# A change to a kernel

A Trainium2 kernel in raw Bass. Each change is traced through the code before it is run; then its result is given, and at the end why.

## The inputs

From the reference program:

~~~python
kernel_name = 'mk_lm_tower_d1_tok_ids256_r4_a9478b'
~~~

The reference program's inputs, by name, type and shape:

~~~text
x: int32 [128, 128]
L0_tok_emb_table: float32 [25001, 64]
L0_tok_geo_table: float32 [25001, 64]
L0_tok_visit_table: float32 [25001, 24]
L0_tok_w_item: float32 [64, 64]
L0_tok_b_item: float32 [64]
L0_tok_w_geo: float32 [64, 64]
L0_tok_b_geo: float32 [64]
L0_tok_w_visit: float32 [24, 64]
L0_tok_b_visit: float32 [64]
L0_tok_w_fuse: float32 [192, 64]
L0_tok_b_fuse: float32 [64]
L0_tok_ln_gamma: float32 [64]
L0_tok_ln_beta: float32 [64]
L0_attn_Wq: float32 [64, 64]
L0_attn_bq: float32 [64]
L0_attn_Wk: float32 [64, 64]
L0_attn_bk: float32 [64]
L0_attn_Wv: float32 [64, 64]
L0_attn_bv: float32 [64]
L0_attn_Wo: float32 [64, 64]
L0_attn_bo: float32 [64]
L0_ffn_attention_mask: float32 [8, 1, 1, 1024]
L0_ffn_wr: float32 [64, 1]
L0_ffn_br: float32 [1]
L0_ffn_w1: float32 [64, 256]
L0_ffn_b1: float32 [256]
L0_ffn_w2: float32 [256, 64]
L0_ffn_b2: float32 [64]
~~~

## The kernel

This version passes the check below. Parts that the changes do not touch are left out, as marked.

~~~python
from contextlib import ExitStack
import concourse.bass as bass
from concourse import mybir
F32 = mybir.dt.float32
F32R = mybir.dt.float32r
BF16 = mybir.dt.bfloat16
I32 = mybir.dt.int32
ALU = mybir.AluOpType
ACT = mybir.ActivationFunctionType
AX = mybir.AxisListType.X
P = 128
D = 64
VD = 24
FEAT = 2 * D + VD
HEADS = 4
HD = D // HEADS
HID = 4 * D
GB = 4
NG = P // GB
GT = GB * P
KEEP = P // 2 - 1
LN_EPS = 1e-5
SCALE = HD ** -0.5
# ... lines 24 to 26 left out
PARTS = ((0, TAIL), (TAIL, P))
DVE_SUMS = ((0, 16), (16, 8), (24, 16), (40, 8), (48, 8), (56, 8), (TAIL, 8), (P - GB, GB))
POOL_SUMS = ((64, 8), (72, 8), (80, 8), (88, 8), (96, 8), (104, 8), (TAIL + 8, 4))
ACT_SCALES = (2, 5)
# ... lines 31 to 37 stand in the diff
    ("b_ig", 1), ("b_vi", 1), ("b_fu", 1), ("b_q", 1), ("b_k", 1), ("b_1", 2), ("lo_row", 1),
]
COL, _at = {}, 0
for _n, _c in _COLS:
# ... lines 42 to 48 stand in the diff
            return ctx.enter_context(nc.sbuf_tensor(name, shape, dt))
        def sem(name):
# ... lines 51 to 61 stand in the diff
        ident_bf = sb("ident_bf", [P, P], BF16)
        ones_r = sb("ones_r", [P, P], F32R)
        g_tenth = sb("g_tenth", [P, D])
        b_tenth = sb("b_tenth", [P, D])
        bq_lo = sb("bq_lo", [P, 1])
# ... lines 67 to 69 left out
        R = sb("R", [P, P, D])
        Y = sb("Y", [P, P, D])
        W = sb("W", [P, P])
        idx = [sb(f"idx{p}", [P, GB], I32) for p in range(2)]
        G = [sb(f"G{p}", [P, GB, FEAT]) for p in range(2)]
        gv = sb("gv", [P, GB, VD])
        ig_in = sb("ig_in", [P, GT])
        vi_in = sb("vi_in", [P, P])
        cat = sb("cat", [P, GT])
# ... lines 79 to 82 left out
        rs1, rs2, rs3 = (sb(f"rs{n}", [P, GB]) for n in (1, 2, 3))
        minus_half = sb("minus_half", [P, GB])
        t1 = sb("t1", [P, GB, D])
# ... lines 86 to 93 stand in the diff
        k_pair = [sb(f"k_pair{p}", [P, 2, GT], F32R) for p in range(2)]
        k_bd = sb("k_bd", [P, GB, HEADS, P], F32R)
        k_hi = [sb(f"k_hi{p}", [P, GT], F32R) for p in range(2)]
        k_lo = [sb(f"k_lo{p}", [P, GT], F32R) for p in range(2)]
        V = [sb(f"V{p}", [P, GB, HEADS, HD + 1]) for p in range(2)]
        neg_max = sb("neg_max", [P, P])
        max_t = sb("max_t", [GB * HEADS, P], F32R)
        max_row = sb("max_row", [P, GB, HEADS * P], F32R)
        prob = sb("prob", [P, GB, HEADS, P])
        rsum = sb("rsum", [P, GB, HEADS])
# ... lines 104 to 111 stand in the diff
        left = sb("left", [P, P])
        top = sb("top", [P, 8])
        over = sb("over", [P, P])
        equal = sb("equal", [P, P])
        order = sb("order", [P, P])
# ... lines 117 to 123 stand in the diff
        zeros_ready = sem("zeros_ready")
        bd_zeros_ready = sem("bd_zeros_ready")
        ids_ready = sem("ids_ready")
# ... lines 127 to 129 left out
        S = {n: sem(n) for n in (
            "idx_ready", "gv_ready", "gt_ready", "vt_ready", "gt_out", "vt_out", "ig_ready",
            "vi_ready",
# ... lines 133 to 144 stand in the diff
            sem(n) for n in ("wT_ready", "vector_step", "coefT_ready", "cT_ready", "coef_ready"))
        scaled, summed, pool_scaled, pool_summed = (
            sem(n) for n in ("scaled", "summed", "pool_scaled", "pool_summed"))
# ... lines 148 to 150 left out
        def wait(eng, name, per, g, k=None, alone=False):
            k = per if k is None else k
            if type(g) is int:
                if g < 0:
                    return
                if g >= NG:
                    g, k = NG - 1, per
            eng.wait_ge(S[name], g * per + k)
            if alone and type(g) is not int:
                eng.sem_inc(passed, 1)
        def ends(eng, name, per, g, k=None, alone=False):
            if type(g) is int:
                wait(eng, name, per, g, k, alone)
        def on(g):
            return type(g) is not int or 0 <= g < NG
        def of(tile, g):
            return tile[:, bass.ds(g * GB, GB)]
        def pipeline(eng, step, ahead=2):
# ... lines 169 to 173 left out
                    step(t * 2 + (FIRST + odd), odd, t + FIRST // 2)
            for i in range(FIRST + 2 * turns, NG + 2):
# ... lines 176 to 183 stand in the diff
        @block.sync
        def _(sp):
            sp.dma_start(ids_sb[:, :], ids).then_inc(ids_in, 16)
            sp.dma_start(wt[:, :], packed).then_inc(consts_in, 16)
            sp.wait_ge(zeros_ready, 4)
            sp.wait_ge(bd_zeros_ready, 1)
            def step(i, odd, half):
                b, c = i + 1, i
                if on(c):
                    wait(sp, "max_t_ready", 1, c)
                    wait(sp, "st_ready", GB, c - 1)
                    sp.dma_start(max_row[0:1, :, :].rearrange("p b (h q) -> p (b h) q", h=HEADS
                                                              ).bitcast(F32),
                                 max_t[:, :].bitcast(F32)).then_inc(S["max_row_in"], 16)
                if on(b):
                    wait(sp, "kh_ready", 1, b)
                    wait(sp, "s_ready", GB, b - 1)
                    for h in range(HEADS):
                        rows = slice(32 * h, 32 * h + 32)
                        sp.dma_start(k_bd[rows, :, h, :].bitcast(F32),
                                     k_hi[1 - odd][rows, :].rearrange("p (b k) -> p b k", b=GB
                                                                      ).bitcast(F32)
                                     ).then_inc(S["k_bd_in"], 16)
                    wait(sp, "st_ready", GB, b - 2)
                    for pair in range(2):
                        rows = slice(64 * pair, 64 * pair + 64)
# ... lines 210 to 212 left out
                    wait(sp, "qs_ready", 1, b)
                    for h in range(HEADS):
                        rows = slice(32 * h, 32 * h + 32)
# ... lines 216 to 221 left out
                    wait(sp, "kl_ready", 1, b)
                    for pair in range(2):
                        rows = slice(64 * pair, 64 * pair + 64)
# ... lines 225 to 228 left out
            def store(first, count):
                sp.dma_start(out[first:first + count, :, :].rearrange("b t d -> t b d"),
                             R[:, first:first + count, :]).then_inc(stored, 16)
# ... lines 232 to 243 left out
        def _(pool):
            def fetch(g, par):
                pool.tensor_copy(idx[par][:, :], of(idx_all, g)).then_inc(S["idx_ready"], 1)
                wait(pool, "idx_ready", 1, g, alone=True)
                wait(pool, "gt_ready", 1, g - 2, alone=True)
                wait(pool, "gv_ready", 1, g - 2, alone=True)
                wait(pool, "u_ready", 1, g - 2, alone=True)
# ... lines 251 to 255 left out
            def rstd(mv, rs, src, dst, g):
                wait(pool, src, 1, g, alone=True)
                pool.tensor_scalar(rs[:, :], mv[:, :, 1], LN_EPS, None, ALU.add
                                   ).then_inc(S[dst], 1)
                wait(pool, dst, 2, g, 1, alone=True)
                pool.tensor_tensor(rs[:, :], rs[:, :], minus_half[:, :], ALU.pow
                                   ).then_inc(S[dst], 1)
            def visit(g, par, g_half):
                pool.wait_ge(gathered[par], g_half * 64 + 64)
                wait(pool, "vt_ready", 1, g - 1, alone=True)
# ... lines 266 to 273 left out
            for p in range(2):
                last = pool.memset(V[p][:, :, :, HD:HD + 1], 1.0)
            last.then_inc(zeros_ready, 1)
# ... lines 277 to 279 left out
            def add_routed(n):
                first, count = POOL_SUMS[n]
                part = slice(first, first + count)
# ... lines 283 to 288 left out
            def step(i, odd, half):
# ... lines 290 to 294 left out
                if on(d):
                    wait(pool, "x3_ready", 1, d, alone=True)
                    wait(pool, "w_ready", 1, d - 1, alone=True)
                    pool.tensor_tensor(xw[:, :, :], x3[:, :, :],
                                       w["wr"].unsqueeze(1).to_broadcast([P, GB, D]), ALU.mult
                                       ).then_inc(S["xw_ready"], 1)
                    pool.tensor_tensor(of(R, d), of(R, d), x3[:, :, :], ALU.add
                                       ).then_inc(S["r_ready"], 1)
                if on(a):
                    wait(pool, "h1_ready", 1, a - 1, alone=True)
# ... lines 305 to 308 left out
                    wait(pool, "u0_ready", 1, a, alone=True)
# ... lines 310 to 313 left out
                if on(a):
                    rstd(mv1, rs1, "mv1_ready", "rs1_ready", a)
                    wait(pool, "rs1_ready", 2, a, alone=True)
# ... lines 317 to 320 left out
                if type(i) is int and i >= NG - 1:
                    pool.wait_ge(coef_ready, 1)
                    wait(pool, "y_ready", 1, TAIL // GB - 1)
                    last = len(POOL_SUMS) - 1
# ... lines 325 to 331 left out
        def _(act):
            def scale_routed(n):
                act.wait_ge(coef_ready, 1)
                wait(act, "y_ready", 1, TAIL // GB - 1)
                first, count = DVE_SUMS[n]
                for q in range(first, first + count):
                    last = act.activation(Y[:, q, :], Y[:, q, :], ACT.Copy, scale=coef[:, q:q + 1])
                last.then_inc(act_scaled, 1)
# ... lines 340 to 346 left out
            def step(i, odd, half):
                a, b, c, e, d = i + 2, i + 1, i, i - 1, i - 2
                if on(a):
                    wait(act, "gt_ready", 1, a)
                    act.activation(ig_in[:, :], bank[4][:, :], ACT.Copy).then_inc(S["gt_out"], 1)
                    wait(act, "vt_ready", 1, a)
                    act.activation(vi_in[0:GB * VD, :], bank[5][0:GB * VD, 0:P], ACT.Copy
                                   ).then_inc(S["vt_out"], 1)
                    wait(act, "ig_ready", 1, a)
                    act.activation(cat[:, :], bank[6][:, :], ACT.Gelu, bias=w["b_ig"]
                                   ).then_inc(S["cat_ready"], 1)
                    wait(act, "vi_ready", 1, a)
                    act.activation(catv[:, :], bank[7][:, 0:2 * P], ACT.Gelu, bias=w["b_vi"]
                                   ).then_inc(S["catv_ready"], 1)
                if on(a):
                    wait(act, "fu_ready", 1, a)
                    ends(act, "ft_ready", 1, a - 1)
                    act.activation(fused[:, :], bank[6][:, 0:2 * P], ACT.Gelu, bias=w["b_fu"]
                                   ).then_inc(S["fused_ready"], 1)
# ... lines 366 to 403 stand in the diff
                        wait(act, "st_ready", GB, c, s + 1)
                        act.activation(prob[:, s, :, :].rearrange("p h q -> p (h q)"),
                                       bank[s][:, :], ACT.Exp, scale=SCALE
                                       ).then_inc(S["prob_ready"], 1)
                    if s == 0 and on(e) and not late(i):
# ... lines 409 to 411 left out
        def _(dve):
            dve.wait_ge(ids_in, 16)
            dve.tensor_scalar(idx_all[:, :], ids_sb[:, :], 0, 25000, ALU.max, ALU.min
                              ).then_inc(ids_ready, 1)
            dve.tensor_scalar(valid[:, :], ids_sb[:, :], 0, None, ALU.not_equal
# ... lines 417 to 433 stand in the diff
            dve.tensor_copy(wo_part[:, 1, :], wo_rest[:, 0, :]).then_inc(vector_step, 1)
            dve.wait_ge(vector_step, 3)
            dve.tensor_tensor(wo_rest[:, 1, :], wo_rest[:, 0, :], wo_part[:, 1, :], ALU.subtract
# ... lines 437 to 439 left out
            for tile in q_bd:
                dve.memset(tile[:, :, :, :, :].bitcast(F32), 0.0)
            dve.memset(k_bd[:, :, :, :].bitcast(F32), 0.0).then_inc(bd_zeros_ready, 1)
# ... lines 443 to 445 left out
            def stats(src, st, done, g):
                for b in range(GB):
                    last = dve.bn_stats(st[:, b, :], src(b))
                last.then_inc(S[done], 1)
            def moments(st, mv, st_done, mv_done, g):
                wait(dve, st_done, 1, g, alone=True)
                for b in range(GB):
                    last = dve.bn_aggr(mv[:, b, :], st[:, b, :])
                last.then_inc(S[mv_done], 1)
            def normalize(dst, src, mv, rs, done, g):
                for b in range(GB):
# ... lines 457 to 468 stand in the diff
            n = [setup_steps]
            def done(ins):
# ... lines 471 to 473 left out
            def take_weights(part):
                rows = slice(0, PARTS[part][1] - PARTS[part][0])
                dve.wait_ge(wT_ready, part + 1)
                done(dve.tensor_scalar(wt_rank[rows, :], bank[4 * (1 - part)][rows, 0:P],
                                       w["br"][rows, :], None, ALU.add))
            def rounds(part, r0, r1):
                rows = slice(0, PARTS[part][1] - PARTS[part][0])
                for r in range(r0, r1):
                    src = left if r else wt_rank
                    done(dve.max(top[rows, :], src[rows, :]))
                    done(dve.match_replace(left[rows, :], top[rows, :], src[rows, :], LOWEST))
            def select(part):
                rows = slice(0, PARTS[part][1] - PARTS[part][0])
                done(dve.max(top[rows, :], left[rows, :]))
# ... lines 488 to 500 left out
            def take_coef(part):
                dve.wait_ge(cT_ready, part + 1)
                first, end = PARTS[part]
                dve.tensor_copy(coef[:, first:end], bank[4][:, 0:end - first]
                                ).then_inc(coef_ready, 1)
                dve.wait_ge(coef_ready, part + 1)
            def add_routed(n):
                first, count = DVE_SUMS[n]
                part = slice(first, first + count)
                if n in ACT_SCALES:
                    dve.wait_ge(act_scaled, ACT_SCALES.index(n) + 1)
                else:
                    dve.tensor_tensor(Y[:, part, :], Y[:, part, :],
                                      coef[:, part].unsqueeze(2).to_broadcast([P, count, D]),
                                      ALU.mult).then_inc(scaled, 1)
                    dve.wait_ge(scaled, n + 1 - sum(m < n for m in ACT_SCALES))
                dve.tensor_tensor(R[:, part, :], R[:, part, :], Y[:, part, :], ALU.add
                                  ).then_inc(summed, 1)
# ... lines 519 to 525 stand in the diff
                for s in seqs:
                    wait(dve, "s_ready", GB, c, s + 1)
                    dve.tensor_reduce(neg_max[:, HEADS * s:HEADS * s + HEADS],
                                      bank[s][:, :].rearrange("p (h k) -> p h k", h=HEADS),
                                      AX, ALU.max, negate=True).then_inc(S["max_ready"], 1)
            def step(i, odd, half):
                a, b, c, e, d = i + 2, i + 1, i, i - 1, i - 2
                if on(d):
                    wait(dve, "wo_ready", 1, d)
                    dve.tensor_tensor(of(R, d), of(R, d),
                                      wo_bank(d)[:, 0:GB * D].rearrange("p (b d) -> p b d", b=GB),
                                      ALU.add).then_inc(S["h2_ready"], 1)
                if on(b):
                    moments(st2, mv2, "st2_ready", "mv2_ready", b)
                if on(d):
                    wait(dve, "h2_ready", 1, d, alone=True)
                    stats(kept(d), st3, "st3_ready", d)
                if on(c):
                    maxima(c, (0,))
                if on(d):
                    moments(st3, mv3, "st3_ready", "mv3_ready", d)
                if on(c):
                    maxima(c, (1,))
                if type(i) is int and i == NG - 2:
# ... lines 550 to 560 stand in the diff
                    add_routed(1 if i == NG else 4)
# ... lines 562 to 572 stand in the diff
                    wait(dve, "pv_ready", 1, e)
                    dve.reciprocal(rsum[:, :, :], pv[:, :, :, HD]).then_inc(S["rsum_ready"], 1)
                    wait(dve, "rsum_ready", 1, e)
                    ends(dve, "ot_ready", 1, e - 1)
                    dve.tensor_tensor(
                        o[:, :, 0:D].rearrange("p b (h d) -> p b h d", h=HEADS), pv[:, :, :, 0:HD],
                        rsum[:, :, :].unsqueeze(3).to_broadcast([P, GB, HEADS, HD]), ALU.mult
                    ).then_inc(S["o_ready"], 1)
                if on(b):
                    wait(dve, "qm_ready", 1, b)
# ... lines 583 to 590 stand in the diff
                if on(b):
# ... lines 592 to 599 stand in the diff
                    wait(dve, "mv1_ready", 1, a)
                    for s in range(GB):
                        last = dve.scalar_tensor_tensor(t1[:, s, :], ft[:, s, :], mv1[:, s, 0:1],
                                                        g_tenth[:, :], ALU.subtract, ALU.mult)
                    last.then_inc(S["t1_ready"], 1)
# ... lines 605 to 624 stand in the diff
                    wait(dve, "rm1_ready", 1, a)
                    for s in range(GB):
                        last = dve.scalar_tensor_tensor(kept(a)(s), t1[:, s, :], rs1[:, s:s + 1],
                                                        u[:, s, :], ALU.mult, ALU.add)
                    last.then_inc(S["h1_ready"], 1)
                if on(a):
                    wait(dve, "h1_ready", 1, a, alone=True)
# ... lines 632 to 637 left out
                if type(i) is int and i == NG - 1:
                    take_coef(0)
                    wait(dve, "r_ready", 1, TAIL // GB - 1)
                    add_routed(0)
                if on(d) and not late(i):
# ... lines 643 to 653 left out
            wait(dve, "r_ready", 1, NG - 1)
# ... lines 655 to 659 left out
        def _(pe):
            pe.wait_ge(consts_ready, 1)
            pe.wait_ge(zeros_ready, 3)
            mm = nc.tensor.matmul
            def attention_t(e):
                ends(pe, "o_ready", 1, e)
                wait(pe, "t1_ready", 1, e + 3)
                for s in range(GB):
                    last = mm(bank[5][:, s * P // 2:(s + 1) * P // 2].bitcast(BF16),
                              o[:, s, :], ident_bf[:, :], start=True, stop=True,
                              is_transpose=True)
                last.then_inc(S["ot_ready"], 1)
            def project(e):
                wait(pe, "o_t_ready", 1, e)
                if late(e + 1):
                    ends(pe, "prob_ready", GB, e)
                else:
                    ends(pe, "hid_ready", 2, e - 1)
                for s in range(GB):
                    for n in range(3):
                        last = mm(wo_bank(e)[:, s * D:(s + 1) * D],
                                  o_t[0:D + 1, s * P:(s + 1) * P], wo_part[0:D + 1, n, :],
                                  start=(n == 0), stop=(n == 2))
                last.then_inc(S["wo_ready"], 1)
            def ffn_second(d):
# ... lines 685 to 692 stand in the diff
                first, end = PARTS[part]
                wait(pe, "w_ready", 1, end // GB - 1)
                wait(pe, "v_out", 1, NG - 2 + part)
                mm(bank[4 * (1 - part)][0:end - first, 0:P], W[:, first:end], ident,
                   start=True, stop=True, is_transpose=True).then_inc(wT_ready, 1)
            def coefficients(part):
                rows = slice(0, PARTS[part][1] - PARTS[part][0])
                pe.wait_ge(coefT_ready, part + 1)
                mm(bank[4][:, rows], coef_t[rows, :], ident[rows, rows],
                   start=True, stop=True, is_transpose=True).then_inc(cT_ready, 1)
            def values(e, odd, seqs):
                for s in seqs:
                    for h in range(HEADS):
                        at = (s * HEADS + h) * (HD + 1)
                        last = mm(bank[5][:, at:at + HD + 1], prob[:, s, h, :],
                                  V[1 - odd][:, s, h, :], start=True, stop=True)
# ... lines 709 to 720 stand in the diff
                a, b, c, e, d = i + 2, i + 1, i, i - 1, i - 2
                if type(i) is int and i == NG - 2:
# ... lines 723 to 725 left out
                if on(a):
                    pe.wait_ge(gathered[odd], (half + 1) * 64 + 64)
                    wait(pe, "v_out", 1, a - 2)
                    for s in range(GB):
                        last = mm(bank[4][:, s * P:(s + 1) * P], G[odd][:, s, 0:2 * D], ident,
                                  start=True, stop=True, is_transpose=True)
                    last.then_inc(S["gt_ready"], 1)
                if on(a):
                    wait(pe, "gv_ready", 1, a)
                    ends(pe, "t1_ready", 1, a - 1)
                    wait(pe, "o_t_ready", 1, a - 4)
                    mm(bank[5][0:GB * VD, 0:P], gv[:, :, :].rearrange("p b d -> p (b d)"), ident,
                       start=True, stop=True, is_transpose=True).then_inc(S["vt_ready"], 1)
                if on(c):
                    wait(pe, "k_bd_in", 64, c)
# ... lines 741 to 748 stand in the diff
                    wait(pe, "h2_ready", 1, a - 4)
                    mm(bank[6][:, :], w["w_ig"], ig_in[:, :], start=True, stop=True
                       ).then_inc(S["ig_ready"], 1)
                if on(e):
                    ends(pe, "prob_ready", GB, e)
                    ends(pe, "v_out", 1, e)
                    wait(pe, "vt_out", 1, e + 3)
                    values(e, odd, (0,))
                if on(a):
                    wait(pe, "vt_out", 1, a)
                    ends(pe, "y_ready", 1, a - 5)
                    for n in range(2):
                        last = mm(bank[7][:, n * P:(n + 1) * P],
                                  w["w_vi"][0:GB * VD, n * P:(n + 1) * P], vi_in[0:GB * VD, :],
                                  start=True, stop=True)
                    last.then_inc(S["vi_ready"], 1)
                if on(e):
                    values(e, odd, (1,))
                if on(a):
                    wait(pe, "catv_ready", 1, a)
                    mm(bank[6][:, 0:2 * P], w["w_fv"], catv[:, :], start=True, stop=False)
                    for n, wf in enumerate(("w_fe", "w_fo")):
                        last = mm(bank[6][:, 0:2 * P], w[wf],
                                  cat[:, :].rearrange("p (r s q) -> p s r q", r=2, s=2)[:, n],
# ... lines 773 to 783 stand in the diff
                    values(e, odd, (2,))
                if on(c):
                    wait(pe, "max_ready", GB, c)
                    mm(bank[0][:, 0:P], neg_max[:, :], ident, start=True, stop=True,
# ... lines 788 to 811 stand in the diff
                if type(i) is int and i == NG + 1:
                    ffn_second(NG - 2)
                if on(a):
                    wait(pe, "fused_ready", 1, a)
                    wait(pe, "o_ready", 1, a - 3)
                    for n in range(2):
                        last = mm(bank[5][:, n * P:(n + 1) * P], fused[:, n * P:(n + 1) * P],
                                  ident, start=True, stop=True, is_transpose=True)
                    last.then_inc(S["ft_ready"], 1)
                if on(d):
# ... lines 822 to 850 stand in the diff
                if on(d) and not late(i):
                    ffn_second(d)
                if on(e) and not late(i):
# ... lines 854 to 857 left out
def kernel(x, L0_tok_emb_table, L0_tok_geo_table, L0_tok_visit_table, L0_tok_w_item,
           L0_tok_b_item, L0_tok_w_geo, L0_tok_b_geo, L0_tok_w_visit, L0_tok_b_visit,
           L0_tok_w_fuse, L0_tok_b_fuse, L0_tok_ln_gamma, L0_tok_ln_beta, L0_attn_Wq, L0_attn_bq,
           L0_attn_Wk, L0_attn_bk, L0_attn_Wv, L0_attn_bv, L0_attn_Wo, L0_attn_bo,
           L0_ffn_attention_mask, L0_ffn_wr, L0_ffn_br, L0_ffn_w1, L0_ffn_b1, L0_ffn_w2,
           L0_ffn_b2):
    import numpy as np
    import concourse.bacc as bacc
    from concourse.bass_utils import run_bass_kernel_spmd
    c = {n: np.zeros((P, b - a), np.float32) for n, (a, b) in COL.items()}
    def per_head(wt):
        wt = wt.reshape(wt.shape[0], HEADS, 1, HD)
# ... lines 870 to 876 stand in the diff
    for s in range(GB):
        at = (s // 2) * P + (s % 2) * D
        c["w_vi"][s * VD:(s + 1) * VD, at:at + D] = np.asarray(L0_tok_w_visit)
    wf = np.asarray(L0_tok_w_fuse)
    c["w_fe"][:, :D] = c["w_fo"][:, D:] = wf[:P]
    c["w_fv"][:D, :D] = c["w_fv"][D:, D:] = wf[P:]
    c["w_2"][:, :D], c["w_2"][:, D:] = np.asarray(L0_ffn_w2)[:P], np.asarray(L0_ffn_w2)[P:]
    c["w_o"][:D], c["w_o"][D] = np.asarray(L0_attn_Wo).T, np.asarray(L0_attn_bo)
    c["ident"][:] = np.eye(P, dtype=np.float32)
    for n, src in (("gamma", L0_tok_ln_gamma), ("beta", L0_tok_ln_beta), ("bv", L0_attn_bv),
                   ("b2", L0_ffn_b2), ("wr", L0_ffn_wr), ("br", L0_ffn_br)):
        c[n][:] = np.asarray(src).reshape(1, -1)
    c["b_ig"][:D, 0], c["b_ig"][D:, 0] = np.asarray(L0_tok_b_item), np.asarray(L0_tok_b_geo)
    for n, src in (("b_vi", L0_tok_b_visit), ("b_fu", L0_tok_b_fuse)):
        c[n][:D, 0] = c[n][D:, 0] = np.asarray(src)
    for n, src in (("b_q", L0_attn_bq), ("b_k", L0_attn_bk)):
        c[n][:, 0] = per_head(np.asarray(src).reshape(1, D))[0]
    c["b_1"][:, 0], c["b_1"][:, 1] = np.asarray(L0_ffn_b1)[:P], np.asarray(L0_ffn_b1)[P:]
    c["lo_row"][:, 0] = np.arange(P) // HD % 2
# ... lines 896 to 908 left out
~~~

## The check

Each version is built for the chip and then run in the instruction-level simulator with its race detector on. The run must end, and the outputs must be finite and agree with the reference within bounds. A version can fail by a data race, a semaphore race, a deadlock, NaN or inf, wrong values, a read of memory that it has not written, or a refusal by the build. The simulator fills memory that was never written with NaN and refuses most reads of bytes that still belong to an earlier tile.

## Change 1, to the kernel above

~~~diff
--- before.py
+++ after.py
@@ -31,7 +31,7 @@
 STORES = "DPDDPDDPPPDPDPD"
 SPLIT_ROUNDS = 4
 _COLS = [
-    ("w_q", P), ("w_k", P), ("w_v", D), ("w_1", HID),
+    ("w_q", P), ("w_k", P), ("w_v", P), ("w_1", HID),
     ("w_ig", P), ("w_vi", 2 * P), ("w_fe", P), ("w_fo", P), ("w_fv", P), ("w_2", 2 * D),
     ("w_o", D), ("ident", P),
     ("gamma", D), ("beta", D), ("bv", D), ("b2", D), ("wr", D), ("br", 1),
@@ -42,7 +42,6 @@
     COL[_n] = (_at, _at + _c)
     _at += _c
 PACKED = _at
-SPLIT = COL["w_1"][1]
 def build(nc, ids, table, packed, out):
     with ExitStack() as ctx:
         def sb(name, shape, dt=F32):
@@ -51,11 +50,6 @@
             return ctx.enter_context(nc.semaphore(name))
         wt = sb("wt", [P, PACKED])
         w = {n: wt[:, a:b] for n, (a, b) in COL.items()}
-        w_hi = sb("w_hi", [P, SPLIT], F32R)
-        w_lo = sb("w_lo", [P, SPLIT], F32R)
-        hi = {n: w_hi[:, COL[n][0]:COL[n][1]] for n in ("w_q", "w_k", "w_1")}
-        lo = {n: w_lo[:, COL[n][0]:COL[n][1]] for n in ("w_q", "w_k", "w_1")}
-        v_parts = sb("v_parts", [P, 2, D], F32R)
         wo_part = sb("wo_part", [P, 3, D], BF16)
         wo_rest = sb("wo_rest", [P, 2, D])
         ident = w["ident"]
@@ -86,8 +80,7 @@
         u = sb("u", [P, GB, D])
         u0 = sb("u0", [P, GB, D])
         x2 = sb("x2", [P, GB, D])
-        x2s = sb("x2s", [P, GB, 2, D], F32R)
-        x2t = sb("x2t", [P, GT], F32R)
+        x2t = sb("x2t", [P, 2 * P])
         q_mask = sb("q_mask", [P, GT])
         q_s = sb("q_s", [P, GT], F32R)
         q_bd = [sb(f"q_bd{p}", [P, GB, 2, 2, P], F32R) for p in range(2)]
@@ -104,8 +97,7 @@
         o = sb("o", [P, GB, P], BF16)
         o_t = sb("o_t", [P, GT], BF16)
         x3 = sb("x3", [P, GB, D])
-        x3s = sb("x3s", [P, GB, 2, D], F32R)
-        x3t = sb("x3t", [P, GT], F32R)
+        x3t = sb("x3t", [P, 2 * P])
         xw = sb("xw", [P, GB, D])
         hid = sb("hid", [P, 2, GT])
         wt_rank = sb("wt_rank", [P, P])
@@ -117,7 +109,8 @@
         room = sb("room", [P, 1])
         coef_t = sb("coef_t", [P, P])
         coef = sb("coef", [P, P])
-        bank = [ctx.enter_context(nc.psum_tensor(f"bank{n}", [P, 512], F32)) for n in range(8)]
+        psum = ctx.enter_context(nc.psum_tensor("psum", [P, 8, 512], F32))
+        bank = [psum[:, n, :] for n in range(8)]
         ids_in = sem("ids_in")
         consts_in = sem("consts_in")
         consts_ready = sem("consts_ready")
@@ -133,12 +126,12 @@
             "cat_ready", "catv_ready", "fu_ready", "fused_ready", "ft_ready",
             "st1_ready", "mv1_ready", "rs1_ready", "rm1_ready", "t1_ready",
             "u0_ready", "u_ready", "h1_ready", "st2_ready", "mv2_ready", "rs2_ready", "x2_ready",
-            "x2h_ready", "x2s_ready", "xt_ready", "x2t_ready", "q_ready", "k_ready", "v_ready",
-            "qm_ready", "qs_ready", "kh_ready", "kl_ready", "v_lo_ready", "v_out", "k_bd_in",
+            "xt_ready", "x2t_ready", "q_ready", "k_ready", "v_ready",
+            "qm_ready", "qs_ready", "kh_ready", "kl_ready", "v_out", "k_bd_in",
             "s_ready", "max_ready", "mt_ready", "max_t_ready", "max_row_in", "st_ready",
             "prob_ready", "pv_ready", "rsum_ready", "o_ready", "ot_ready", "o_t_ready", "wo_ready",
-            "h2_ready", "st3_ready", "mv3_ready", "rs3_ready", "x3_ready", "x3h_ready",
-            "x3s_ready", "xw_ready", "w_ready", "r_ready", "x3t_ready", "x3t_out", "f1_ready",
+            "h2_ready", "st3_ready", "mv3_ready", "rs3_ready", "x3_ready",
+            "xw_ready", "w_ready", "r_ready", "x3t_ready", "x3t_out", "f1_ready",
             "hid_ready", "f2_ready", "y_ready",
         )}
         wT_ready, vector_step, coefT_ready, cT_ready, coef_ready = (
@@ -176,8 +169,17 @@
                 step(i, i % 2, i // 2)
         def late(i):
             return type(i) is int and i >= NG
-        def ffn_bank(d, n):
-            return bank[2 - n] if late(d + 1) else bank[7 - n]
+        def ffn_bank(d):
+            return 1 if late(d + 1) else 6
+        Q_BANKS, K_BANKS = (1, 4), (2, 3)
+        def two_banks(banks, part=0):
+            first, last = banks
+            return psum[:, first:last + 1:last - first, part * 2 * P:(part + 1) * 2 * P]
+        def by_row(tile):
+            return tile.rearrange("p (r n) -> p r n", r=2)
+        def slot(s):
+            at = s % 2 * 2 + s // 2
+            return slice(at * P, (at + 1) * P), at
         def wo_bank(e):
             return bank[3] if late(e + 1) else bank[6]
         block = ctx.enter_context(nc.Block())
@@ -366,38 +368,40 @@
                 if on(b):
                     wait(act, "xt_ready", 1, b)
                     ends(act, "v_ready", 1, b - 1)
-                    act.activation(x2t[:, :], bank[4][:, :], ACT.Copy).then_inc(S["x2t_ready"], 1)
+                    act.activation(x2t[:, :], bank[4][:, 0:2 * P], ACT.Copy).then_inc(S["x2t_ready"], 1)
                 if on(c):
                     wait(act, "mt_ready", 1, c)
                     ends(act, "max_row_in", 16, c - 1)
                     act.activation(max_t[:, :], bank[0][0:GB * HEADS, 0:P], ACT.Copy
                                    ).then_inc(S["max_t_ready"], 1)
                 if on(b):
-                    wait(act, "q_ready", 1, b)
+                    wait(act, "q_ready", 2, b)
                     ends(act, "qs_ready", 1, b - 1)
-                    act.activation(q_mask[:, :].bitcast(F32R), bank[4][:, :], ACT.Identity,
-                                   bias=bq_lo[:, :], scale=w["lo_row"]).then_inc(S["qm_ready"], 1)
+                    act.activation(by_row(q_mask[:, :]).bitcast(F32R), two_banks(Q_BANKS),
+                                   ACT.Identity, bias=bq_lo[:, :], scale=w["lo_row"]
+                                   ).then_inc(S["qm_ready"], 1)
                 if late(i):
                     scale_routed(ACT_SCALES[i - NG])
                 if on(d):
                     wait(act, "x3t_ready", 1, d)
-                    act.activation(x3t[:, :], ffn_bank(d, 0)[:, :], ACT.Copy
+                    act.activation(x3t[:, :], bank[ffn_bank(d) + 1][:, 0:2 * P], ACT.Copy
                                    ).then_inc(S["x3t_out"], 1)
                 if on(e) and late(i):
                     attention_out(e)
                 if on(b):
-                    wait(act, "k_ready", 1, b)
+                    wait(act, "k_ready", 2, b)
                     if on(b - 2):
                         act.wait_ge(k_pair_in[1 - odd], (half + odd) * 64)
                     ends(act, "k_bd_in", 64, b - 2)
-                    act.activation(k_hi[1 - odd][:, :], bank[3][:, :], ACT.Identity,
+                    act.activation(by_row(k_hi[1 - odd][:, :]), two_banks(K_BANKS), ACT.Identity,
                                    bias=w["b_k"]).then_inc(S["kh_ready"], 1)
                 if on(d):
                     ends(act, "f2_ready", 1, d - 1)
                     for m in range(2):
-                        wait(act, "f1_ready", 2, d, m + 1)
-                        act.activation(hid[:, m, :], ffn_bank(d, m)[:, :], ACT.Gelu_apprx_tanh,
-                                       bias=w["b_1"][:, m:m + 1]).then_inc(S["hid_ready"], 1)
+                        wait(act, "f1_ready", 4, d)
+                        act.activation(by_row(hid[:, m, :]), two_banks((ffn_bank(d), ffn_bank(d) + 1), m),
+                                       ACT.Gelu_apprx_tanh, bias=w["b_1"][:, m:m + 1]
+                                       ).then_inc(S["hid_ready"], 1)
                 for s in range(GB):
                     if on(c):
                         ends(act, "pv_ready", 1, c - 1)
@@ -417,17 +421,12 @@
                               ).then_inc(ids_ready, 1)
             dve.memset(ones_r[:, :].bitcast(F32), 1.0)
             dve.wait_ge(consts_in, 16)
-            dve.tensor_copy(w_hi[:, :], wt[:, 0:SPLIT])
-            dve.tensor_copy(v_parts[:, 0, :], w["w_v"])
             dve.tensor_copy(wo_part[:, 0, :], w["w_o"])
             dve.tensor_copy(ident_bf[:, :], ident)
             dve.tensor_scalar(g_tenth[:, :], w["gamma"], 0.1, None, ALU.mult)
             dve.tensor_scalar(b_tenth[:, :], w["beta"], 0.1, None, ALU.mult)
             dve.tensor_tensor(bq_lo[:, :], w["b_q"], w["lo_row"], ALU.mult).then_inc(vector_step, 1)
             dve.wait_ge(vector_step, 1)
-            dve.tensor_tensor(w_lo[:, :], wt[:, 0:SPLIT], w_hi[:, :].bitcast(F32), ALU.subtract)
-            dve.tensor_tensor(v_parts[:, 1, :], w["w_v"], v_parts[:, 0, :].bitcast(F32),
-                              ALU.subtract)
             dve.tensor_tensor(wo_rest[:, 0, :], w["w_o"], wo_part[:, 0, :], ALU.subtract
                               ).then_inc(vector_step, 1)
             dve.wait_ge(vector_step, 2)
@@ -457,12 +456,6 @@
                     last = dve.tensor_scalar(dst[:, b, :], src(b), mv[:, b, 0:1], rs[:, b:b + 1],
                                              ALU.subtract, ALU.mult)
                 last.then_inc(S[done], 1)
-            def split_hi(dst, src, done):
-                dve.tensor_copy(dst[:, :, 0, :], src[:, :, :]).then_inc(S[done], 1)
-            def split_lo(dst, src, hi_done, done, g):
-                wait(dve, hi_done, 1, g)
-                dve.tensor_tensor(dst[:, :, 1, :], src[:, :, :], dst[:, :, 0, :].bitcast(F32),
-                                  ALU.subtract).then_inc(S[done], 1)
             def kept(g):
                 return lambda s: R[:, bass.ds(g * GB + s, 1), :].rearrange("p b d -> p (b d)")
             ft = bank[5][:, 0:GB * D].rearrange("p (b d) -> p b d", b=GB)
@@ -519,7 +512,7 @@
             def ffn_out(d):
                 wait(dve, "f2_ready", 1, d)
                 dve.tensor_tensor(
-                    of(Y, d), ffn_bank(d, 0)[:, 0:GB * D].rearrange("p (b d) -> p b d", b=GB),
+                    of(Y, d), bank[ffn_bank(d) + 1][:, 0:GB * D].rearrange("p (b d) -> p b d", b=GB),
                     w["b2"].unsqueeze(1).to_broadcast([P, GB, D]), ALU.add
                 ).then_inc(S["y_ready"], 1)
             def maxima(c, seqs):
@@ -550,11 +543,8 @@
                     take_weights(0)
                 if on(b):
                     wait(dve, "rs2_ready", 2, b)
+                    ends(dve, "xt_ready", 1, b - 1)
                     normalize(x2, kept(b), mv2, rs2, "x2_ready", b)
-                    wait(dve, "x2_ready", 1, b)
-                    ends(dve, "xt_ready", 1, b - 1)
-                    split_hi(x2s, x2, "x2h_ready")
-                    split_lo(x2s, x2, "x2h_ready", "x2s_ready", b)
                 if on(c):
                     maxima(c, (2, 3))
                 if late(i):
@@ -562,11 +552,8 @@
                 if on(d):
                     wait(dve, "rs3_ready", 2, d)
                     ends(dve, "r_ready", 1, d - 1)
+                    ends(dve, "x3t_ready", 1, d - 1)
                     normalize(x3, kept(d), mv3, rs3, "x3_ready", d)
-                    wait(dve, "x3_ready", 1, d)
-                    ends(dve, "x3t_ready", 1, d - 1)
-                    split_hi(x3s, x3, "x3h_ready")
-                    split_lo(x3s, x3, "x3h_ready", "x3s_ready", d)
                 if on(e):
                     pv = bank[5][:, 0:GB * HEADS * (HD + 1)].rearrange(
                         "p (b h d) -> p b h d", b=GB, h=HEADS)
@@ -583,8 +570,9 @@
                     if on(c):
                         dve.wait_ge(q_bd_in[odd], half * 128 + 128)
                     ends(dve, "s_ready", GB, b - 1)
-                    dve.scalar_tensor_tensor(q_s[:, :], bank[4][:, :], w["b_q"], q_mask[:, :],
-                                             ALU.add, ALU.subtract).then_inc(S["qs_ready"], 1)
+                    dve.scalar_tensor_tensor(by_row(q_s[:, :]), two_banks(Q_BANKS), w["b_q"],
+                                             by_row(q_mask[:, :]), ALU.add, ALU.subtract
+                                             ).then_inc(S["qs_ready"], 1)
                 if on(a):
                     wait(dve, "ft_ready", 1, a, alone=True)
                     stats(lambda s: ft[:, s, :], st1, "st1_ready", a)
@@ -592,8 +580,8 @@
                     wait(dve, "kh_ready", 1, b)
                     if on(b - 2):
                         dve.wait_ge(k_pair_in[1 - odd], (half + odd) * 64)
-                    dve.scalar_tensor_tensor(k_lo[1 - odd][:, :], bank[3][:, :], w["b_k"],
-                                             k_hi[1 - odd][:, :].bitcast(F32),
+                    dve.scalar_tensor_tensor(by_row(k_lo[1 - odd][:, :]), two_banks(K_BANKS), w["b_k"],
+                                             by_row(k_hi[1 - odd][:, :]).bitcast(F32),
                                              ALU.add, ALU.subtract).then_inc(S["kl_ready"], 1)
                 if on(a):
                     moments(st1, mv1, "st1_ready", "mv1_ready", a)
@@ -605,20 +593,15 @@
                 if on(b):
                     wait(dve, "v_ready", 1, b)
                     ends(dve, "pv_ready", 1, b - 2)
-                    v_new = V[1 - odd][:, :, :, 0:HD]
-                    v_ps = bank[4][:, :].rearrange("p (b k h d) -> p b k h d", b=GB, k=2, h=HEADS)
                     dve.tensor_tensor(
-                        v_new, v_ps[:, :, 1],
+                        V[1 - odd][:, :, :, 0:HD],
+                        bank[4][:, 0:GB * D].rearrange("p (b h d) -> p b h d", b=GB, h=HEADS),
                         w["bv"].rearrange("p (h d) -> p h d", h=HEADS).unsqueeze(1).to_broadcast(
-                            [P, GB, HEADS, HD]), ALU.add).then_inc(S["v_lo_ready"], 1)
+                            [P, GB, HEADS, HD]), ALU.add).then_inc(S["v_out"], 1)
                 if on(d):
                     wait(dve, "xw_ready", 1, d)
                     dve.tensor_reduce(of(W, d), xw[:, :, :], AX, ALU.add
                                       ).then_inc(S["w_ready"], 1)
-                if on(b):
-                    wait(dve, "v_lo_ready", 1, b)
-                    dve.tensor_tensor(v_new, v_new, v_ps[:, :, 0], ALU.add
-                                      ).then_inc(S["v_out"], 1)
                 if on(a):
                     ends(dve, "t1_ready", 1, a)
                     ends(dve, "u_ready", 1, a)
@@ -685,8 +668,8 @@
                 wait(pe, "hid_ready", 2, d)
                 for s in range(GB):
                     for m in range(2):
-                        last = mm(ffn_bank(d, 0)[:, s * D:(s + 1) * D],
-                                  hid[:, m, s * P:(s + 1) * P], w["w_2"][:, m * D:(m + 1) * D],
+                        last = mm(bank[ffn_bank(d) + 1][:, s * D:(s + 1) * D],
+                                  hid[:, m, slot(s)[0]], w["w_2"][:, m * D:(m + 1) * D],
                                   start=(m == 0), stop=(m == 1))
                 last.then_inc(S["f2_ready"], 1)
             def weights_t(part):
@@ -709,12 +692,12 @@
                 return last
             def scores_t(c, odd, seqs):
                 for s in seqs:
-                    tok = slice(s * P, (s + 1) * P)
+                    tok, at = slot(s)
                     mm(bank[s][:, :], ones_r[:, :], max_row[:, s, :], start=True, stop=False)
                     for pair in range(2):
                         last = mm(bank[s][:, pair * 2 * P:(pair + 1) * 2 * P],
                                   k_pair[odd][:, pair, tok],
-                                  q_bd[odd][:, s, pair, :, :].rearrange("p h q -> p (h q)"),
+                                  q_bd[odd][:, at, pair, :, :].rearrange("p h q -> p (h q)"),
                                   start=False, stop=(pair == 1))
                     last.then_inc(S["st_ready"], 1)
             def step(i, odd, half):
@@ -741,8 +724,9 @@
                     ends(pe, "qs_ready", 1, c)
                     for s in range(GB):
                         wait(pe, "prob_ready", GB, c - 1, s + 1)
-                        mm(bank[s][:, :], q_s[:, s * P:(s + 1) * P],
-                           k_bd[:, s, :, :].rearrange("p h k -> p (h k)"), start=True, stop=True
+                        tok, at = slot(s)
+                        mm(bank[s][:, :], q_s[:, tok],
+                           k_bd[:, at, :, :].rearrange("p h k -> p (h k)"), start=True, stop=True
                            ).then_inc(S["s_ready"], 1)
                 if on(a):
                     wait(pe, "gt_out", 1, a)
@@ -773,11 +757,11 @@
                                   start=False, stop=(n == 1))
                     last.then_inc(S["fu_ready"], 1)
                 if on(b):
-                    wait(pe, "x2s_ready", 1, b)
+                    wait(pe, "x2_ready", 1, b)
                     ends(pe, "gt_out", 1, b + 1)
-                    for s in range(GB):
-                        last = mm(bank[4][:, s * P:(s + 1) * P],
-                                  x2s[:, s, :, :].rearrange("p k d -> p (k d)").bitcast(F32),
+                    for j in range(2):
+                        last = mm(bank[4][:, j * P:(j + 1) * P],
+                                  x2[:, 2 * j:2 * j + 2, :].rearrange("p r d -> p (r d)"),
                                   ident, start=True, stop=True, is_transpose=True)
                     last.then_inc(S["xt_ready"], 1)
                 if on(e):
@@ -788,24 +772,27 @@
                        is_transpose=True).then_inc(S["mt_ready"], 1)
                 if on(b):
                     wait(pe, "x2t_ready", 1, b)
-                    mm(bank[4][:, :], hi["w_q"], x2t[:, :], start=True, stop=False)
-                    mm(bank[4][:, :], lo["w_q"], x2t[:, :], start=False, stop=True
-                       ).then_inc(S["q_ready"], 1)
+                    ends(pe, "max_ready", GB, b - 1)
+                    for r in range(2):
+                        rows = slice(r * D, r * D + D)
+                        mm(bank[Q_BANKS[r]][:, 0:2 * P], w["w_q"][rows, :], x2t[rows, :],
+                           start=True, stop=True, tile_position=(r * D, 0)
+                           ).then_inc(S["q_ready"], 1)
+                    for r in range(2):
+                        rows = slice(r * D, r * D + D)
+                        mm(bank[K_BANKS[r]][:, 0:2 * P], w["w_k"][rows, :], x2t[rows, :],
+                           start=True, stop=True, tile_position=(r * D, 0)
+                           ).then_inc(S["k_ready"], 1)
                 if on(e):
                     values(e, odd, (3,)).then_inc(S["pv_ready"], 1)
                 if on(d):
-                    wait(pe, "x3s_ready", 1, d)
+                    wait(pe, "x3_ready", 1, d)
                     ends(pe, "catv_ready", 1, d + 4)
-                    for s in range(GB):
-                        last = mm(ffn_bank(d, 0)[:, s * P:(s + 1) * P],
-                                  x3s[:, s, :, :].rearrange("p k d -> p (k d)").bitcast(F32),
+                    for j in range(2):
+                        last = mm(bank[ffn_bank(d) + 1][:, j * P:(j + 1) * P],
+                                  x3[:, 2 * j:2 * j + 2, :].rearrange("p r d -> p (r d)"),
                                   ident, start=True, stop=True, is_transpose=True)
                     last.then_inc(S["x3t_ready"], 1)
-                if on(b):
-                    ends(pe, "max_ready", GB, b - 1)
-                    mm(bank[3][:, :], hi["w_k"], x2t[:, :], start=True, stop=False)
-                    mm(bank[3][:, :], lo["w_k"], x2t[:, :], start=False, stop=True
-                       ).then_inc(S["k_ready"], 1)
                 if on(e) and late(i):
                     attention_t(e)
                     project(e)
@@ -822,29 +809,29 @@
                     wait(pe, "x3t_out", 1, d)
                     ends(pe, "fused_ready", 1, d + 4)
                     for m in range(2):
-                        cols = slice(m * P, (m + 1) * P)
-                        mm(ffn_bank(d, m)[:, :], hi["w_1"][:, cols], x3t[:, :],
-                           start=True, stop=False)
-                        mm(ffn_bank(d, m)[:, :], lo["w_1"][:, cols], x3t[:, :],
-                           start=False, stop=True
-                           ).then_inc(S["f1_ready"], 1)
+                        for r in range(2):
+                            rows = slice(r * D, r * D + D)
+                            mm(bank[ffn_bank(d) + r][:, m * 2 * P:(m + 1) * 2 * P],
+                               w["w_1"][rows, m * P:(m + 1) * P], x3t[rows, :],
+                               start=True, stop=True, tile_position=(r * D, 0)
+                               ).then_inc(S["f1_ready"], 1)
                 if on(b):
                     wait(pe, "qs_ready", 1, b)
-                    for s in range(GB):
-                        last = mm(bank[4][:, s * P:(s + 1) * P], x2t[:, s * P:(s + 1) * P],
-                                  v_parts[:, :, :].rearrange("p k d -> p (k d)"),
-                                  start=True, stop=True)
+                    for j in range(2):
+                        last = mm(bank[4][:, j * P:(j + 1) * P], x2t[:, j * P:(j + 1) * P],
+                                  w["w_v"], start=True, stop=True)
                     last.then_inc(S["v_ready"], 1)
                 if on(c):
                     wait(pe, "max_row_in", 16, c)
                     pe.wait_ge(q_bd_in[odd], half * 128 + 128)
                     pe.wait_ge(k_pair_in[odd], half * 64 + 64)
-                    scores_t(c, odd, (0,))
+                    wait(pe, "qs_ready", 1, c + 1)
+                    scores_t(c, odd, (0, 1))
                 if on(c):
-                    scores_t(c, odd, (1, 2))
+                    wait(pe, "kl_ready", 1, c + 1)
+                    scores_t(c, odd, (2,))
                     if type(c) is int and c == NG - 1:
                         coefficients(0)
-                    wait(pe, "kl_ready", 1, c + 1)
                     scores_t(c, odd, (3,))
                 if on(e) and not late(i):
                     attention_t(e)
@@ -870,7 +857,7 @@
         return np.broadcast_to(wt, (wt.shape[0], HEADS, 2, HD)).reshape(wt.shape[0], P)
     for n, src in (("w_q", L0_attn_Wq), ("w_k", L0_attn_Wk)):
         c[n][:D] = c[n][D:] = per_head(np.asarray(src).T)
-    c["w_v"][:D] = c["w_v"][D:] = np.asarray(L0_attn_Wv).T
+    c["w_v"][:D, :D] = c["w_v"][D:, D:] = np.asarray(L0_attn_Wv).T
     c["w_1"][:D] = c["w_1"][D:] = np.asarray(L0_ffn_w1)
     c["w_ig"][:D, :D] = np.asarray(L0_tok_w_item)
     c["w_ig"][D:, D:] = np.asarray(L0_tok_w_geo)
~~~

### Trace

1. Inventory, in diff order.
- `_COLS`: `w_v` goes from D to P columns, so PACKED grows by 64 columns. SPLIT, `w_hi`, `w_lo`, `hi`, `lo` and `v_parts` are gone.
- `x2s` and `x3s` are gone. `x2t` and `x3t` become F32 [128, 256].
- The eight PSUM tensors become one [128, 8, 512] tensor, with `bank[n]` as views.
- Semaphores `x2h_ready`, `x2s_ready`, `v_lo_ready`, `x3h_ready` and `x3s_ready` are gone.
- Helpers: `ffn_bank` now returns a bank number (1 or 6); new are `two_banks`, `by_row`, `slot`.
- ACT: `x2t`, `q_mask`, `x3t`, `k_hi` and `hid` read new regions. `q_ready` and `k_ready` are waited at 2 per group, `f1_ready` at 4.
- DVE: the splits are gone, `q_s` and `k_lo` read two banks, and V is one add that increments `v_out`.
- PE: pair transposes, row-tiled Q, K and f1, block-diagonal V, K moved up next to Q, scores waits moved.
- Host: `w_v` is block diagonal.

2. Layout. The transpose of `x2[:, 2 * j:2 * j + 2, :]` puts rows (r, d) and columns token into `bank[4]` at j*128, with s = 2j+r. Q for r writes 256 columns, (j, token), into `Q_BANKS[r]`. `by_row` stores them at r*256 + j*128. `slot(s)` gives at = s%2*2 + s//2, so s=0,1,2,3 gives 0,2,1,3. For s=1 (r=1, j=0) the start is 256, which is right; for s=2 (r=0, j=1) it is 128, also right.

3. Do all consumers use the permutation? S uses `q_s[:, tok]` with `k_bd[:, at, ...]`. The `k_bd` DMA splits `k_hi` columns as (b k), so b is the slot. `scores_t` uses `k_pair[odd][:, pair, tok]` and `q_bd[odd][:, at, ...]`, while `max_row[:, s]` and `prob[:, s]` stay natural, filled from `bank[s]`. The `k_pair` and `q_bd` DMA lines are left out in part; they copy columns of the same tiles. `hid[:, m, slot(s)[0]]` writes columns s*D, in natural order. The order is consistent.

4. V. Output j*128 + r*64 + d equals s*64 + d. `w_v` is zero off its diagonal blocks, so K=128 contracts only row half r. `bank[4][:, 0:GB * D]` is read as (b h d). Values agree.

5. Weights. `w_q`, `w_k` and `w_1` are duplicated in rows 0:64 and 64:128 on the host, so `w["w_q"][rows, :]` with r=1 holds the same matrix. The former K=128 sum of the hi and lo parts becomes a K=64 fp32 product, the same quantity.

6. Slices. Q gives 1:5:3, banks 1 and 4. K gives 2:4:1, banks 2 and 3. FFN gives 6:8:1 or 1:3:1. Each piece is 256 fp32 columns inside one bank, and dim 0 remains the partition. Each DVE instruction has one PSUM input: `q_mask` and `k_hi` are SBUF. ACT writes its results to SBUF.

7. Row tiles. The Trainium skill's PSUM page warns that two row tiles writing one bank at once collide. Q: row 0 goes to bank 1, row 64 to bank 4. K: row 0 to bank 2, row 64 to bank 3. f1: for m=0 and m=1 alike, row 0 goes to bank 6 and row 64 to bank 7. Within each of Q, K and f1 the two tiles never share a bank. Operands start at partitions 0 and 64, matching `tile_position=(r * D, 0)`, and outputs start at 0. The second `start=True` in bank 6 (m=1) clears bits only, and m=0 is already a complete single matmul, so its data stands.

8. Bank 1 is newly used by Q. Does Q(b) overwrite S(c, s=1) before DVE reads it? `ends(pe, "max_ready", GB, b - 1)` acts only for int groups. In the loop, PE has already executed `wait(pe, "max_ready", GB, c)` for `mt_ready`, and c = b-1. This covers banks 1, 2 and 3. The earlier `prob` reads of c-1 were waited before S.

9. Does scores_t(c, 1) overwrite Q before it is read? `wait(pe, "qs_ready", 1, c + 1)` precedes it; DVE's qs follows `qm_ready`, so ACT's read is done too. Banks 2 and 3: `wait(pe, "kl_ready", 1, c + 1)` now precedes `scores_t(c, odd, (2,))`, and kl follows `kh_ready`. At c = NG-1, g = NG clamps to NG-1 with k = per, which is met.

10. First trip: at i=-1, Q(0) and K(0) are produced but no `scores_t` runs. At i=0, S(0) writes banks 2 and 3. Is kl(0) done? `k_bd_in` covers only ACT. But PE first waits `v_out` for a-2 = 0, and DVE increments that after kl(0) on its strict FIFO queue. Ordered. Bank 1 has `ends(pe, "qs_ready", 1, c)` as well.

11. Bank 4: xt waits on `x2_ready`, Q waits `x2t_ready` (ACT's copy), V waits `qs_ready`, and the next G transpose waits `v_out`. At i=NG-2, take_weights reads bank 4 before DVE's `normalize(x2)`, and xt waits for the latter. Coefficients at c=NG-1 come after the last V.

12. Banks 6 and 7. x3t goes to bank 7 after `catv_ready`, which the fu matmul waited in the loop. f1 goes to bank 6 after `fused_ready`, waited by the ft matmul, and to bank 7 after `x3t_out`. `hid` waits for all four f1 increments, so neither m reads while PE writes. ffn_second waits `hid_ready` 2, then writes bank 7; project(e) writes bank 6 after ffn_second, so both hid reads are done. In the late form, banks 1 and 2 serve d=NG-1 while wo uses bank 3, and `prob_ready` for e=NG-1 was waited one step earlier at `values`.

13. PE reads `x2` and `x3` directly now. Can normalize(b) overwrite `x2` before xt(b-1) ends? The int case is `ends(dve, "xt_ready", 1, b - 1)`. In the loop DVE waited `v_ready` for b-1, a later PE matmul. For `x3`, that same `v_ready` wait of the previous step comes after x3t(d-1) on PE. The Pool reads of `x3` keep their earlier guards: `r_ready` in the int steps, `rs3_ready` in the loop. Other accesses of `x2`, if any, are in lines left out.

14. `v_out` now precedes `w_ready`. Does anything take w from v_out? `weights_t` waits both explicitly. Pool waits `w_ready` explicitly.

15. Deadlock? The kl(b) chain is PE k → ACT kh → DVE kl. ACT before kh needs `x3t_ready`; DVE before kl needs `pv_ready` and `ft_ready`. All three PE producers precede the scores waits. Q's `max_ready` wait needs maxima (2,3), which on DVE follow `normalize` of x2 and need nothing from Q. ACT needs `f1_ready`, issued before V. No cycle.

16. Counts: q 2, k 2 and f1 4 increments per group match the printed waits. `vector_step` increments are unchanged, since the removed ones had none. SBUF shrinks, and PSUM is exactly 16 KiB.

17. Weighing: no printed line yields a fault. The riskiest new access is Q and K in banks 1, 2 and 3 across the scores, closed by `max_ready` before and by `qs_ready`/`kl_ready` after. Remaining risk lies in how two-bank strided reads are tracked (banks 1 and 4 read while 2 and 3 are written) and in lines left out. The forecast is a pass.

Verdict before the run: it passes the check (chance of passing: 80 in 100).

### Result

The version failed with a data race.

~~~text
RaceCondition: Single-core race (core 0)
READ(t1) without proper synchronization with prior op WRITE(t1) which is DVE instruction #280, but this READ is only synchronized with DVE instructions through #279.
Prior Instruction I-1857 : DVE TensorScalarPtr wait:S[mv1_ready]>=R[DVE_tmp_1837] out=[dt.float32@t1_set:[[256, 128], [1, 64]]] in=[dt.float32@psum_set+2560:[[4096, 128], [1, 64]], dt.float32@mv1_set:[[8, 128], [1, 1]], dt.float32@g_tenth_set:[[64, 128], [1, 64]]] op0=AluOpType.subtract reverse0=False op1=AluOpType.mult reverse1=False apply_transpose=False is_tensor_scalar_addr=False is_scalar_tensor_tensor=True is_tensor_tensor_scan=False negate_second_output=False 
Current Instruction I-1878 : DVE TensorScalarPtr out=[dt.float32@R_set:R[DVE_tmp_1876][[8192, 128], [1, 64]]] in=[dt.float32@t1_set:[[256, 128], [1, 64]], dt.float32@rs1_set:[[4, 128], [1, 1]], dt.float32@u_set:[[256, 128], [1, 64]]] op0=AluOpType.mult reverse0=False op1=AluOpType.add reverse1=False apply_transpose=False is_tensor_scalar_addr=False is_scalar_tensor_tensor=True is_tensor_tensor_scan=False negate_second_output=False 
~~~

## Trying a fix

The message says that DVE reads `t1` for `kept(a)(s)` (I-1878) while its own write of `t1` (I-1857, DVE #280, s = 0) is not known to be finished; it is synchronized only through #279. That bound fits the last `bn_aggr`, counted by `mv1_ready`. In the loop `a` is no int, so `ends(dve, "t1_ready", 1, a)` emits nothing. Before the change, `wait(dve, "v_lo_ready", 1, b)` stood between: its increment followed the four `t1` writes on DVE, so it covered them. Deleting it set off the race; `v_ready`, `xw_ready` and `rm1_ready` do not count these writes. A repair needs a wait on `t1_ready` in the loop too, just before the reads. The other deleted waits leave no such printed gap: `rs2_ready`, `rs3_ready`, `rsum_ready` and `h1_ready` remain.

~~~diff
--- before.py
+++ after.py
@@ -604,5 +604,5 @@
                                       ).then_inc(S["w_ready"], 1)
                 if on(a):
-                    ends(dve, "t1_ready", 1, a)
+                    wait(dve, "t1_ready", 1, a)
                     ends(dve, "u_ready", 1, a)
                     wait(dve, "rm1_ready", 1, a)
~~~

In the loop the reads now wait for `t1_ready` at a + 1, which the last of the four `t1` writes raises earlier in the same DVE queue, so the wait covers #280 and its three followers and cannot deadlock. The unrolled steps are unchanged. The wait takes the place of the deleted one, and two loop waits in a row already occur at `kh_ready`. What remains is a second fault, hidden so far, in the banks or in left-out lines; a pass is likely. Chance of passing: 85 in 100.

The patched version passed the check.

The run confirms that waiting on `t1_ready` in loop turns is enough for the simulator's race check; the patched version was not run on a chip. It cures the fault with the producer's own count, and the int steps keep their old wait. All of the change stays. That `rm1_ready` does not count the `t1` writes rests on the message, since its producer is left out. The word "needs" in the section above is too strong: a loop wait on `v_out` at `b`, just before the reads, would also cover the four writes, since the V add that raises it comes after them in the DVE queue.

## Why change 1 failed

The rule is the race detector's: on VectorE a later read of the engine's own write needs a wait or an explicit drain, queue order alone not sufficing. The deleted `v_lo_ready` wait supplied one as a side effect. The Trainium skill's VectorE page likewise says DRAIN does not make such a read safe, but measured one intervening DVE operation removing the stale read. Here the V add and W reduction intervene, so harm on a chip is unclear.

The trace in hindsight. Step 14 went wrong by omission. It asked only whether "anything" takes w from `v_out`, and never asked what else the deleted `wait(dve, "v_lo_ready", 1, b)` ordered. Step 1 listed `v_lo_ready` as gone, and step 16 counted increments but not the waits lost. No step followed the read of `t1`. Step 17's "no printed line yields a fault" was therefore false, and the forecast of a pass with it.

The printed code was enough to raise the suspicion. Step 8 had already noted that `ends` acts only for int groups, but the trace did not apply this to DVE's own read-after-write. The unseen `rm1_ready` producer could not be relied on to close it.

Step 10's ordering of `kl` before `v_out` stands: the increment is attached to the V add, a later DVE operation, and PE waits for it.

To carry over. When a change removes a wait, even one on the engine's own instruction, list every earlier access, read or write, which the wait also covered, and check that each later access that relied on it has another wait or an explicit drain that is active in the register-indexed loop, not an `ends` that is empty there.
